# A change to a kernel

A Trainium2 kernel in raw Bass for eight cores. Each change is traced through the code before it is run; then its result is given, and at the end why.

## The inputs

From the reference program:

~~~python
kernel_name = 'mk_decoder_preln_d1_seqx_r4_973a48'
~~~

The reference program's inputs, by name, type and shape, before any split over the cores:

~~~text
x: float32 [8, 512, 256]
ctx_1024: float32 [8, 512, 256]
L0_attn_W_in: float32 [768, 256]
L0_attn_W_out: float32 [256, 256]
L0_attn_f_w1: float32 [2, 64, 1]
L0_attn_f_b1: float32 [2, 64]
L0_attn_f_w2: float32 [2, 256, 64]
L0_attn_f_b2: float32 [2, 256]
L0_xattn_ifgate_w: float32 [16, 768]
L0_xattn_ifgate_b: float32 [16]
L0_xattn_outnorm_w: float32 [256]
L0_ffn_W1: float32 [1024, 256]
L0_ffn_b1: float32 [1024]
L0_ffn_W2: float32 [256, 1024]
L0_ffn_b2: float32 [256]
~~~

## The kernel

This version passes the check below. Parts that the changes do not touch are left out, as marked.

~~~python
from contextlib import ExitStack
import numpy as np
from concourse import mybir
F32 = mybir.dt.float32
F32R = mybir.dt.float32r
BF16 = mybir.dt.bfloat16
ALU = mybir.AluOpType
ACT = mybir.ActivationFunctionType
AX_X = mybir.AxisListType.X
P = 128
CORES = 8
L, D = 512, 256
NT = L // P
KT = D // P
HALF = L // 2
ORDER, HID = 2, 64
NFFT = 2 * L
FJ = 4
WORKED = (1, 0, 2, 3)
MATS = 12
NS = 2 * FJ
FC = NS * P
LN_EPS = 1e-5
NH, DH = 8, 32
HT = P // DH
CAP = 15.0
DEN_EPS, RMS_EPS = 5e-5, 1e-6
V1 = DH + 1
HV = NH * V1
GV = HT * V1
PAIRS = (NT - 1) * NT // 2
NEN = PAIRS + (NT - 1) + NT
NEG = -1e30
FF = 1024
FT = FF // P
Q_EPS = 1e-5
ROUND = 1.5 * 2.0**23
X3_BANKS = ((3, 7), (6, 2))
TWINS = NH // 2
DECAYS = 2 * TWINS
DECAY_BANKS = tuple((3, 7, 6)[n % 3] for n in range(DECAYS))
POOL_DECAYS = (7,)
EXPONENT_MASKED = (2, 6, 7)
BOUND = 1e30
UNFOLDED = (1, 2, 0, 3)
PROJECTED_BANKS = (0, 1, 2, 6)
SCORE_BANKS = (0, 1, 4, 5)
VECTOR_SCORES = (0, 1, 6, 7)
SCALAR_SCORES = (2, 3, 4, 5)
POOL_MASKED = (2, 3)
FF_STEPS = 2 * FT
FF_BANKS = (0, 1, 3, 7)
RESULTS = (slice(0, 2), slice(2, 3), slice(3, 4))
FF_AHEAD = 4
def second_folds(j, cs):
    return ((cs + j) % 2,) if j < FJ // 2 else (0, 1)
def matrix(j, cs):
    return 2 * j + cs if j < FJ // 2 else FJ + 4 * (j - FJ // 2) + 2 * cs
def conv_tokens(t):
    return slice(t * P, (t + 1) * P) if t < NT // 2 else slice((NT - 1 - t) * P, (NT - t) * P)
def gated_tokens(t):
    n = conv_tokens(t)
    return n if t < NT // 2 else slice(L - 1 - n.start, L - 1 - n.stop, -1)
# ... lines 64 to 89 left out
def tables():
# ... lines 91 to 101 left out
    mask = np.tile(np.where(s <= t, 0.0, NEG), (1, 2)).astype(np.float32)
# ... lines 103 to 112 left out
    def __init__(self, eng, sem):
        self.eng, self.sem, self.n = eng, sem, 0
    def mark(self, ins):
        self.n += 1
        ins.then_inc(self.sem, 1)
    def then(self, ins):
        self.mark(ins)
        self.eng.wait_ge(self.sem, self.n)
def decoder_layer(nc, t_in, c_in, out):
    main = ExitStack()
    with main:
        def put(stack, name, shape, dt=F32):
            return stack.enter_context(nc.sbuf_tensor(name, shape, dt))
        def sb(name, shape, dt=F32):
            return put(main, name, shape, dt)
        def sem(name):
            return main.enter_context(nc.semaphore(name))
        bank = [main.enter_context(nc.psum_tensor(f"bank{i}", [P, 512], F32)) for i in range(8)]
# ... lines 131 to 135 left out
        stats = sb("stats", [P, 3, NT, 6])
        mv = sb("mv", [P, 3, NT, 2])
        var = sb("var", [P, 3, NT])
        rstd = sb("rstd", [P, 3, NT])
        half = sb("half", [P, NT])
        rounder = sb("rounder", [P, 1])
        ident = sb("ident", [P, P])
        identb = sb("identb", [P, P], BF16)
        ones = sb("ones", [P, P])
        awake = sb("awake", [P, L], BF16)
        onesrow = sb("onesrow", [NH, L])
        win = sb("win", [P, KT, 3 * D])
        wout = sb("wout", [P, KT, D])
        wg = sb("wg", [P, 6, 2 * NH])
        wkv = sb("wkv", [P, KT, 2 * NH])
        gb = sb("gb", [1, 2 * NH])
        gain = sb("gain", [P, D])
        gain1 = sb("gain1", [P, D])
        b1c = sb("b1c", [P, FT])
        b2c = sb("b2c", [P, D])
        w1n = sb("w1n", [P, KT * FF])
        w2n = sb("w2n", [P, FT * D])
        w1q = sb("w1q", [P, KT * FF], F32R)
        w2q = sb("w2q", [P, FT * D], F32R)
        qsum = sb("qsum", [P, 2])
        qden = sb("qden", [P, 2])
        qrec = sb("qrec", [P, 2])
        ctx = sb("ctx", [P, NT, D])
        k_t = sb("k_t", [P, KT, L])
        k_z = sb("k_z", [P, HT, KT, L])
        cv = sb("cv", [P, NT, NH, V1])
# ... lines 167 to 207 left out
        q_t = put(pb, "q_t", [P, KT, L])
# ... lines 209 to 238 left out
        x3h = put(pc, "x3h", [P, KT, L], F32R)
        x3l = put(pc, "x3l", [P, KT, L], F32R)
        ff = put(pc, "ff", [P, 4, HALF])
        ffh = put(pc, "ffh", [P, 4, HALF], F32R)
        ffl = put(pc, "ffl", [P, 4, HALF], F32R)
        pc.close()
        own_v, own_p = sem("own_v"), sem("own_p")
        s_ldx = [sem(f"s_ldx{i}") for i in range(2)]
        s_ldf, s_ldsum, s_lddif, s_ldw2, s_win, s_fwd, s_inv, s_wout = (sem(n) for n in (
            "s_ldf", "s_ldsum", "s_lddif", "s_ldw2", "s_win", "s_fwd", "s_inv", "s_wout"))
        s_ctx, s_keys, s_gate, s_w1, s_w2, s_late, s_causal, s_cast, s_out = (sem(n) for n in (
            "s_ctx", "s_keys", "s_gate", "s_w1", "s_w2", "s_late", "s_causal", "s_cast", "s_out"))
        s_awake, s_ident, s_kzero = (sem(n) for n in ("s_awake", "s_ident", "s_kzero"))
        s_ldb2, s_ldfs, s_fb0, s_fixed, s_biased = (sem(n) for n in ("s_ldb2", "s_ldfs", "s_fb0", "s_fixed", "s_biased"))
        s_wkv, s_gain, s_floor = sem("s_wkv"), sem("s_gain"), sem("s_floor")
        s_feat, s_silu, s_fold = sem("s_feat"), sem("s_silu"), sem("s_fold")
        s_midp, s_mid, s_fs, s_fsa, s_fsv, s_filt, s_filta = (sem(n) for n in (
            "s_midp", "s_mid", "s_fs", "s_fsa", "s_fsv", "s_filt", "s_filta"))
        s_var, s_rstd = sem("s_var"), sem("s_rstd")
        s_xn, s_tp, s_xt, s_xtv, s_xf = sem("s_xn"), sem("s_tp"), sem("s_xt"), sem("s_xtv"), sem("s_xf")
        s_vp, s_va, s_vv = sem("s_vp"), sem("s_va"), sem("s_vv")
        s_f, s_m, s_fu, s_specc, s_specs, s_first, s_b = (sem(n) for n in (
            "s_f", "s_m", "s_fu", "s_specc", "s_specs", "s_first", "s_b"))
        s_e1, s_e2 = sem("s_e1"), sem("s_e2")
        s_gm, s_gmp, s_vsum, s_v1 = sem("s_gm"), sem("s_gmp"), sem("s_vsum"), sem("s_v1")
        s_g2p, s_g2 = sem("s_g2p"), sem("s_g2")
        s_minus, s_eo, s_v2, s_v2p, s_op, s_res = (sem(n) for n in ("s_minus", "s_eo", "s_v2", "s_v2p", "s_op", "s_res"))
        s_gathered = sem("s_gathered")
        s_qs, s_qp, s_qr, s_qa, s_qc, s_quant = (sem(n) for n in ("s_qs", "s_qp", "s_qr", "s_qa", "s_qc", "s_quant"))
        s_qn, s_qtp, s_qt, s_qtv, s_gp, s_th = (sem(n) for n in ("s_qn", "s_qtp", "s_qt", "s_qtv", "s_gp", "s_th"))
        s_fabs, s_fexp, s_fln, s_gi, s_lsg, s_rowi, s_rowf = (sem(n) for n in (
            "s_fabs", "s_fexp", "s_fln", "s_gi", "s_lsg", "s_rowi", "s_rowf"))
        s_sc, s_sca, s_scv, s_scm, s_aw, s_awh, s_mx, s_ms, s_split, s_aw0 = (sem(n) for n in (
            "s_sc", "s_sca", "s_scv", "s_scm", "s_aw", "s_awh", "s_mx", "s_ms", "s_split", "s_aw0"))
        s_ek, s_ent, s_en, s_vs, s_st, s_bd, s_ip, s_in = (sem(n) for n in (
            "s_ek", "s_ent", "s_en", "s_vs", "s_st", "s_bd", "s_ip", "s_in"))
        s_dx, s_ed, s_pm, s_pmp, s_pv, s_num, s_numa, s_sq, s_ng = (sem(n) for n in (
            "s_dx", "s_ed", "s_pm", "s_pmp", "s_pv", "s_num", "s_numa", "s_sq", "s_ng"))
# ... lines 277 to 280 left out
        def wait_weighed(eng, n):
            pooled = sum(m <= n for m in POOL_DECAYS)
            if pooled:
                eng.wait_ge(s_pmp, pooled)
            eng.wait_ge(s_pm, n + 1 - pooled)
        def wait_scored(eng, h):
            if h in VECTOR_SCORES:
                eng.wait_ge(s_scv, VECTOR_SCORES.index(h) + 1)
            elif h in POOL_MASKED:
                eng.wait_ge(s_scm, POOL_MASKED.index(h) + 1)
            else:
                eng.wait_ge(s_sca, SCALAR_SCORES.index(h) + 1)
        def weighed(n):
            i, h = n // TWINS, 2 * (n % TWINS)
            two, hs = slice(i * HALF, (i + 1) * HALF), slice(h, h + 2)
            return pmat[:, hs, two], sc[:, hs, two], edec[:, hs]
        @block.sync
        def _(sp):
            sp.dma_start(fwb[:].rearrange("p a n -> p (a n)"), t_in["f_wb"].partition_broadcast(P)).then_inc(s_ldf, 16)
            sp.dma_start(time[:], c_in["time"]).then_inc(s_ldf, 16)
            sp.dma_start(sums[:], c_in["sums"]).then_inc(s_ldsum, 16)
            x = t_in["x"].rearrange("(i t p) d -> i p t d", i=2, p=P)
            for i in range(2):
                sp.dma_start(res[:, 2 * i:2 * i + 2], x[i]).then_inc(s_ldx[i], 16)
            sp.dma_start(diffs[:], c_in["diffs"]).then_inc(s_lddif, 16)
            for o in range(ORDER):
                rows = slice(o * HID, (o + 1) * HID)
                sp.dma_start(fw2[rows], t_in["f_w2b"][o, rows]).then_inc(s_ldw2, 16)
            sp.dma_start(win[:], t_in["w_in_t"].rearrange("(k p) n -> p k n", p=P)).then_inc(s_win, 16)
            sp.dma_start(fwd[:], c_in["fwd"]).then_inc(s_fwd, 16)
            sp.dma_start(inv[:], c_in["inv"]).then_inc(s_inv, 16)
            sp.dma_start(w1n[:].rearrange("p (k n) -> p k n", k=KT),
                         t_in["w1_t"].rearrange("(k p) n -> p k n", p=P)).then_inc(s_w1, 16)
            sp.dma_start(w2n[:].rearrange("p (f n) -> p f n", f=FT),
                         t_in["w2_t"].rearrange("(f p) n -> p f n", p=P)).then_inc(s_w2, 16)
            sp.dma_start(wout[:], t_in["w_out_t"].rearrange("(k p) n -> p k n", p=P)).then_inc(s_wout, 16)
            sp.dma_start(wg[:], t_in["gate_t"].rearrange("(k p) n -> p k n", p=P)).then_inc(s_gate, 16)
            sp.dma_start(gb[:], t_in["gate_b"].unsqueeze(0)).then_inc(s_gate, 16)
            sp.dma_start(k_t[:], t_in["ctx_t"].rearrange("(k p) t -> p k t", p=P)).then_inc(s_keys, 16)
            sp.wait_ge(s_kzero, 1)
            for j in range(HT):
                rows = slice(j * DH, (j + 1) * DH)
                sp.dma_start(k_z[rows, j], t_in["ctx_t"].rearrange("(k p) t -> p k t", p=P)[rows]).then_inc(s_keys, 16)
            sp.dma_start(ctx[:], t_in["ctx"].rearrange("(t p) d -> p t d", p=P)).then_inc(s_ctx, 16)
            sp.dma_start(causal[:], c_in["causal"]).then_inc(s_causal, 16)
            sp.dma_start(heads[:], c_in["heads"]).then_inc(s_late, 16)
            sp.dma_start(gain[:], t_in["norm_w"].partition_broadcast(P)).then_inc(s_late, 16)
            sp.dma_start(b2c[:], t_in["b2"].partition_broadcast(P)).then_inc(s_late, 16)
            sp.dma_start(b1c[:], t_in["b1"].rearrange("(f p) -> p f", p=P),
                         allow_slow_non_contiguous=True).then_inc(s_late, 16)
            for i, tiles in enumerate(RESULTS):
                sp.wait_ge(s_ob, i + 1)
                sp.dma_start(out.rearrange("(t p) d -> p t d", p=P)[:, tiles], ob[:, tiles]).then_inc(s_out, 16)
            sp.wait_ge(s_out, 16 * len(RESULTS))
        @block.gpsimd
        def _(pool):
# ... lines 337 to 343 left out
            def inverse_root(n, i, two):
                pool.wait_ge(s_var, n)
                pool.tensor_tensor(rstd[:, i, two], var[:, i, two], half[:, 0:len(range(NT)[two])], ALU.pow).then_inc(s_rstd, 1)
            def spectrum(g):
                pool.wait_ge(s_m, g + 1)
                if g >= 2:
                    pool.wait_ge(s_b, g - 1)
                m = prod[:, g % 2]
                pool.tensor_tensor(spec[:, g % 2, 0], m[:, 0], m[:, 1], ALU.subtract).then_inc(s_specc, 1)
# ... lines 353 to 362 left out
            for j in range(FJ):
                spectrum(j)
            pool.wait_ge(s_gate, 32)
            pool.tensor_tensor(wkv[:], wg[:, KT:2 * KT], wg[:, 2 * KT:3 * KT], ALU.add).then_inc(s_wkv, 1)
            pool.wait_ge(s_gm, 1)
            pool.tensor_tensor(gm[:, 2], eo[:, 0], vg[:, 1, 1], ALU.mult).then_inc(s_gmp, 1)
# ... lines 369 to 374 left out
            pool.wait_ge(s_eo, 3)
            pool.wait_ge(s_g2, KT)
            n, to = conv_tokens(2), gated_tokens(2)
            own.then(pool.tensor_tensor(ypm[:, 1, :, n], eo[:, 0, :, n], eo[:, 1, :, n], ALU.subtract))
# ... lines 379 to 386 left out
            def masked(h):
                pool.wait_ge(s_sca, SCALAR_SCORES.index(h) + 1)
                pool.tensor_tensor(sc[:, h].rearrange("p (c t) -> p c t", c=NT), sc[:, h].rearrange("p (c t) -> p c t", c=NT),
                                   causal[:].unsqueeze(1).to_broadcast([P, NT, P]), ALU.mult).then_inc(s_scm, 1)
            pool.wait_ge(s_causal, 16)
            masked(2)
# ... lines 393 to 403 left out
            def weighted(c):
                i0 = c * (c + 1) // 2
                w = en[:, i0:i0 + c + 1].unsqueeze(3).to_broadcast([P, c + 1, NH, V1])
                pool.tensor_tensor(vs[:, i0:i0 + c + 1], cv[:, 0:c + 1], w, ALU.mult).then_inc(s_vs, 1)
            def weigh_all(n0, n1):
                for n in range(n0, n1):
                    if n in POOL_DECAYS:
                        pool.wait_ge(s_ed, n + 1)
                        wait_scored(pool, 2 * (n % TWINS))
                        wait_scored(pool, 2 * (n % TWINS) + 1)
                        to, score, decay = weighed(n)
                        pool.tensor_tensor(to, score, decay, ALU.mult).then_inc(s_pmp, 1)
# ... lines 416 to 419 left out
            pool.tensor_scalar(floor[:], en[:, PAIRS + NT - 1:NEN], DEN_EPS, None, ALU.add).then_inc(s_floor, 1)
            pool.wait_ge(s_num, 1)
            pool.wait_ge(s_numa, 1)
            pool.tensor_tensor(ng[:, 0:2], num[:, 0:2, :, 0:DH], gain1[:].rearrange("p (h e) -> p h e", h=NH).unsqueeze(1)
                               .to_broadcast([P, 2, NH, DH]), ALU.mult).then_inc(s_ng, 1)
            def residual_bias(i):
                two = slice(2 * i, 2 * i + 2)
                pool.tensor_tensor(rb[:, two], res3[:, two], b2c[:].unsqueeze(1).to_broadcast([P, 2, D]), ALU.add).then_inc(s_rb, 1)
            weigh_all(7, 8)
            inverse_root(5, 2, slice(0, 2))
# ... lines 430 to 434 left out
        def _(act):
            for o in range(ORDER):
                act.dma_start(fb2[:, o], t_in["f_w2b"][o, HID - o * HID].partition_broadcast(P)).then_inc(s_ldb2, 16)
            act.dma_start(fsum[:], c_in["fsum"]).then_inc(s_ldfs, 16)
            act.preload_act_table_set("silu_and_others")
# ... lines 440 to 451 left out
            act.activation(fspec[:, sines:FC:2], bank[0][:, HALF:L:2], ACT.Identity, bias=plus)
            act.activation(fspec[:, sines + 1:FC:2], bank[0][:, HALF + 1:L:2], ACT.Identity, bias=minus_).then_inc(s_fsa, 1)
            act.wait_ge(s_tp, 1)
            act.activation(xn_t[:, 0], bank[3][:], ACT.Copy).then_inc(s_xt, 1)
            def filter_copy(i, n, banks):
                act.wait_ge(s_filt, n)
                for o, where in enumerate(banks):
                    act.activation(filt[:, o, 2 * i:2 * i + 2], bank[where][:].rearrange("p (n d) -> p n d", d=D),
                                   ACT.Copy).then_inc(s_filta, 1)
            def magnitudes(i, wn):
                act.wait_ge((s_w1, s_w2)[i], 16)
                act.activation((ob, rb)[i][:].rearrange("p t d -> p (t d)").bitcast(BF16), wn[:], ACT.Abs, accum_out=qsum[:, i:i + 1]).then_inc(s_qs, 1)
            def values_gate(i, where):
                act.wait_ge(s_vp, i + 1)
                act.activation(vg[:, i // 2, 1], bank[where][:].rearrange("p (a d) -> p a d", a=2),
                               ACT.Copy).then_inc(s_va, 1)
# ... lines 468 to 471 left out
            def gate_copy(k):
                act.wait_ge(s_g2p, k + 1)
                act.activation(g2[:, k], bank[2 + k][:], ACT.Copy).then_inc(s_g2, 1)
            def second_differences(o):
                for pm in range(2):
                    act.wait_ge((s_b if pm else (s_e1, s_e2)[o]), (o + 1) * FJ if pm else 1)
                    if o == 0:
                        act.activation(minus[:, pm], bank[pm][:, D:2 * D], ACT.Copy).then_inc(s_minus, 1)
                    else:
                        act.activation(minus[:, pm].rearrange("p (k n) -> p k n", k=KT),
                                       bank[4 + pm][:].rearrange("p (k s n) -> p k s n", k=KT, s=2)[:, :, 1],
                                       ACT.Copy).then_inc(s_minus, 1)
            def first_slot(o):
                n = WORKED.index(0)
                g = o * FJ + n
                act.wait_ge(s_specc, g + 1)
                act.wait_ge(s_specs, g + 1)
                act.activation(spec[0:1, n % 2], prod[0:1, n % 2, 0:2], ACT.Copy).then_inc(s_first, 1)
            first_slot(0)
            magnitudes(0, w1n)
            second_differences(0)
            gate_copy(0)
            gate_copy(1)
            magnitudes(1, w2n)
            act.activation(identb[:], ident[:], ACT.Copy)
            def scale_round(i, wn):
                act.wait_ge(s_qr, i + 1)
                act.activation(wn[:], wn[:], ACT.Copy, bias=ROUND, scale=qrec[:, i:i + 1]).then_inc(s_qa, 1)
            def take_off(i, wn, wq):
                act.wait_ge(s_qc, i + 1)
                act.activation(wq[:], wn[:], ACT.Identity, bias=rounder[:]).then_inc(s_quant, 1)
            scale_round(0, w1n)
            first_slot(1)
            second_differences(1)
            scale_round(1, w2n)
            take_off(0, w1n, w1q)
            for i, t in enumerate(UNFOLDED):
                act.wait_ge(s_gathered, i + 1)
                act.activation(res2[:, t], bank[PROJECTED_BANKS[i]][:, 0:D], ACT.Copy).then_inc(s_res, 1)
            for i in range(2):
                act.wait_ge(s_qtp, 2 * i + 1)
                act.activation(q_t[:, 0, i * HALF:(i + 1) * HALF], bank[(6, 4)[i]][:, i * HALF:(i + 1) * HALF], ACT.Copy).then_inc(s_qt, 1)
            act.wait_ge(s_gp, 1)
            act.activation(th[:], bank[3][:, 0:NT * 2 * NH].rearrange("p (c n) -> p c n", c=NT), ACT.Tanh, scale=1.0 / CAP).then_inc(s_th, 1)
# ... lines 516 to 518 left out
            act.wait_ge(s_fexp, 1)
            act.activation(fln[:], fexp[:], ACT.Ln, bias=ones[:, 0:1]).then_inc(s_fln, 1)
            def scores(h):
                act.wait_ge(s_sc, h + 1)
                act.activation(sc[:, h], bank[SCORE_BANKS[h % HT]][:], ACT.Copy, scale=float(DH) ** -0.5).then_inc(s_sca, 1)
            scores(2)
            act.wait_ge(s_aw, 1)
            for c in range(2):
                act.activation(aw2[2 * DH * c:2 * DH * c + NH],
# ... lines 528 to 537 left out
            def decays(n):
                act.wait_ge(s_dx, n + 1)
                if n >= TWINS:
                    wait_weighed(act, n - TWINS)
                h = 2 * (n % TWINS)
                act.activation(edec[:, h:h + 2].rearrange("p h t -> p (h t)"), bank[DECAY_BANKS[n]][:], ACT.Exp).then_inc(s_ed, 1)
# ... lines 544 to 556 left out
            def squares(n, tiles):
                if n:
                    act.wait_ge(s_num, n)
                return act.activation(sq[:, tiles], num[:, tiles, :, 0:DH], ACT.Square)
            act.wait_ge(s_pv, 1)
            act.activation(num[:, 0], bank[4][:, 0:HV].rearrange("p (h e) -> p h e", h=NH), ACT.Copy).then_inc(s_numa, 1)
            act.wait_ge(s_numa, 1)
            squares(0, slice(0, 1)).then_inc(s_sq, 1)
            act.wait_ge(s_ent, 2)
# ... lines 566 to 568 left out
            def guess(i):
                two = slice(2 * i, 2 * i + 2)
                act.wait_ge(s_rms, i + 1)
                act.activation(tiny[:, 5, two], tiny[:, 4, two], ACT.Ln).then_inc(s_rln, 1)
                act.wait_ge(s_rln, i + 1)
                act.activation(tiny[:, 6, two], tiny[:, 5, two], ACT.Exp, scale=-0.5).then_inc(s_rf, 1)
# ... lines 575 to 578 left out
            def upper(i):
                two = slice(i * HALF, (i + 1) * HALF)
                for k in range(KT):
                    act.wait_ge(s_xp, 2 * i + k + 1)
                    act.activation(x3h[:, k, two], bank[X3_BANKS[i][k]][:, two], ACT.Copy).then_inc(s_xh, 1)
# ... lines 584 to 588 left out
            for n in range(FF_STEPS):
# ... lines 590 to 596 left out
                if n == 1:
                    guess(1)
                act.activation(ff[:, n % 4], bank[b][:, 0:HALF], ACT.Relu, bias=b1c[:, f:f + 1]).then_inc(s_fr, 1)
        @block.tensor
        def _(pe):
            def stay_awake(n, where):
                for _ in range(n):
                    pe.matmul(bank[where][:], awake[:, 0:P], awake[:], start=True, stop=True)
# ... lines 605 to 610 left out
            last.then_inc(s_fs, 1)
            pe.matmul(bank[2][:, 0:2], feat[:, 4], time[:, 7:9], start=True, stop=True).then_inc(s_midp, 1)
            pe.wait_ge(s_lddif, 16)
            for i in range(2):
                pe.matmul(bank[1][:], fold[:, 1, i], diffs[:, i], start=(i == 0), stop=False, skip_group_check=True)
            nyquist = bank[1][:, HALF:HALF + 2]
            for i in range(2):
                pe.matmul(nyquist, fold[:, 0, i], sums[:, i, L:L + 2], start=False, stop=False, skip_group_check=True)
            pe.matmul(nyquist, feat[:, 4], time[:, 9:11], start=False, stop=True, skip_group_check=True).then_inc(s_fs, 1)
            def filters(i, banks):
                for n in range(2 * i, 2 * i + 2):
                    for o, where in enumerate(banks):
                        rows = slice(o * HID, (o + 1) * HID)
                        last = pe.matmul(bank[where][:, (n % 2) * D:(n % 2 + 1) * D], fspec[rows, n * P:(n + 1) * P], fw2[rows],
                                         start=True, stop=True, tile_position=(rows.start, 0))
                last.then_inc(s_filt, 1)
# ... lines 627 to 649 left out
            def forward(o, n):
                g, j = o * FJ + n, WORKED[n]
                if g >= 2:
                    pe.wait_ge(s_fu, g - 1)
                for cs in (1, 0) if o else (0, 1):
                    if o and n == 0:
                        pe.wait_ge(s_v1, 2 - part(j, cs))
                    folds = second_folds(j, cs)
                    for i, u in enumerate(folds):
                        last = pe.matmul(bank[6 + g % 2][:, cs * D:(cs + 1) * D], fwd[:, matrix(j, cs) + i],
                                         (vf2 if o else vg[:, :, 0])[:, part(j, cs), u], start=(i == 0), stop=(i == len(folds) - 1))
                last.then_inc(s_f, 1)
            def part(j, cs):
                return cs if j < FJ // 2 else 1 - cs
            def backward1(n):
# ... lines 665 to 667 left out
                for cs in range(2) if j < FJ // 2 else (1, 0):
                    pe.wait_ge(s_specs if cs else s_specc, n + 1)
                    for i, u in enumerate(second_folds(j, cs)):
                        last = pe.matmul(bank[part(j, cs)][:, u * D:(u + 1) * D], inv[:, matrix(j, cs) + i],
# ... lines 672 to 676 left out
            def backward2(n):
# ... lines 678 to 680 left out
                for cs in range(2) if j < FJ // 2 else (1, 0):
                    pe.wait_ge(s_specs if cs else s_specc, FJ + n + 1)
                    folds, m = second_folds(j, cs), matrix(j, cs)
                    for k in range(KT):
# ... lines 685 to 691 left out
            def gate2(k):
                for c in range(KT):
                    last = pe.matmul(bank[2 + k][:], win[:, c, 2 * D + k * P:2 * D + (k + 1) * P], xn_t[:, c],
                                     start=(c == 0), stop=(c == KT - 1))
                last.then_inc(s_g2p, 1)
            def magnitude(i, where):
                pe.wait_ge(s_qs, i + 1)
                pe.matmul(bank[where][:, 0:2], ones[:], qsum[:, i:i + 1].to_broadcast([P, 2]), start=True, stop=True).then_inc(s_qp, 1)
            pe.wait_ge(s_va, 2)
            pe.wait_ge(s_vv, 2)
# ... lines 702 to 704 left out
            forward(0, 1)
            filters(1, (2, 3))
            pe.wait_ge(s_filta, 4)
            filters(3, (4, 5))
            pe.wait_ge(s_inv, 16)
            backward1(0)
            forward(0, 2)
            backward1(1)
            forward(0, 3)
            backward1(2)
            backward1(3)
            pe.wait_ge(s_biased, 2 * ORDER)
            gate2(0)
            gate2(1)
            magnitude(0, 4)
            def gates(q, c):
                src, w = (q_t, wg) if q else (k_t, wkv)
                for k in range(KT):
                    last = pe.matmul(bank[3][:, c * 2 * NH:(c + 1) * 2 * NH], src[:, k, c * P:(c + 1) * P], w[:, k],
                                     start=False, stop=(q and k == KT - 1),
                                     skip_group_check=True)
                return last
            pe.wait_ge(s_g2, KT)
            pe.wait_ge(s_wkv, 1)
            pe.wait_ge(s_keys, 16 * (1 + HT))
            pe.wait_ge(s_gate, 32)
            pe.matmul(bank[3][:, 0:NT * 2 * NH], onesrow[0:1, 0:P], gb[0:1].unsqueeze(1).to_broadcast([1, NT, 2 * NH]),
                      start=True, stop=False, skip_group_check=True)
            gates(False, 0)
            forward(1, 0)
            forward(1, 1)
            for c in range(1, NT):
                gates(False, c)
            magnitude(1, 2)
            forward(1, 2)
            pe.wait_ge(s_qr, 1)
            backward2(0)
            forward(1, 3)
            for j in range(1, FJ):
                backward2(j)
            pe.wait_ge(s_wout, 16)
            pe.wait_ge(s_qr, 2)
            pe.wait_ge(s_fu, 2 * FJ)
            for i, t in enumerate(UNFOLDED):
                pe.matmul(bank[PROJECTED_BANKS[i]][:, 0:D], ident[:], res[:, t], start=True, stop=False)
            for i, t in enumerate(UNFOLDED):
                if t == 2:
                    pe.wait_ge(s_v2p, 1)
# ... lines 753 to 755 left out
                    last = pe.matmul(bank[PROJECTED_BANKS[i]][:, 0:D], v2[:, k, t * P:(t + 1) * P], wout[:, k],
                                     start=False, stop=(k == KT - 1))
                last.then_inc(s_op, 1)
            stay_awake(9, 7)
            for i, t in enumerate(UNFOLDED):
                pe.wait_ge(s_qn, i + 1)
                for k in range(KT):
                    last = pe.transpose(bank[(6, 4)[t // 2] + k][:, t * P:(t + 1) * P], qn[:, t, k * P:(k + 1) * P], ident[:])
                    if i >= 2:
                        last.then_inc(s_qtp, 1)
            stay_awake(1, 2)
            for i in range(2):
                pe.wait_ge(s_qt, i + 1)
                pe.wait_ge(s_qtv, i + 1)
                for c in range(2 * i, 2 * i + 2):
                    last = gates(True, c)
            last.then_inc(s_gp, 1)
            def scores(h):
                if h - HT in VECTOR_SCORES:
                    pe.wait_ge(s_scv, VECTOR_SCORES.index(h - HT) + 1)
                elif h >= HT:
                    pe.wait_ge(s_sca, SCALAR_SCORES.index(h - HT) + 1)
                for c in range(NT):
                    t = slice(c * P, (c + 1) * P)
                    last = pe.matmul(bank[SCORE_BANKS[h % HT]][:, t], k_z[:, h % HT, h // HT, t], q_t[:, h // HT, t],
                                     start=True, stop=True)
                last.then_inc(s_sc, 1)
            def rows(src, where):
                for c in range(NT):
                    last = pe.transpose(bank[where][0:NH, c * P:(c + 1) * P], src[:, c], ident[:])
                return last
# ... lines 787 to 792 left out
            pe.wait_ge(s_lsg, 1)
            rows(lsg, 2).then_inc(s_rowf, 1)
            for h in range(3, NH):
                scores(h)
            def decay(n):
                i = n // TWINS
                if n >= 3:
                    pe.wait_ge(s_ed, n - 2)
                if n == 0:
                    pe.wait_ge(s_aw0, 1)
                    pe.wait_ge(s_split, 2)
                for e in range(2):
                    h, out_ = 2 * (n % TWINS) + e, bank[DECAY_BANKS[n]][:, e * HALF:(e + 1) * HALF]
                    if n in EXPONENT_MASKED:
                        pe.matmul(out_, identb[:], mask[:], start=True, stop=False, skip_group_check=True)
                    pe.matmul(out_, aw2[:, i], pick[:, h].rearrange("p c s -> p (c s)"), start=n not in EXPONENT_MASKED, stop=False,
                              skip_group_check=True)
                    last = pe.matmul(out_, pick[:, h, 0], mx2[:, i * HALF:(i + 1) * HALF], start=False, stop=True,
                                     skip_group_check=True)
                last.then_inc(s_dx, 1)
            def remainders(n0, n1):
                for n in range(n0, n1):
                    last = pe.transpose(bank[2][:, n * NH:(n + 1) * NH], ek[:, n], ident[0:NH, 0:NH])
                last.then_inc(s_ent, 1)
            def states(i):
                for k in range(KT):
                    for c in ((0,), (1, 2))[i]:
                        for j in range(c + 1):
                            last = pe.matmul(bank[k][:, c * GV:(c + 1) * GV], ctx[:, j, k * P:(k + 1) * P],
                                             vs[:, c * (c + 1) // 2 + j].rearrange("p h e -> p (h e)")[:, k * GV:(k + 1) * GV],
                                             start=(j == 0), stop=(j == c))
                    last.then_inc(s_st, 1)
            def query_states(i):
                for k in range(KT):
                    pe.wait_ge(s_bd, KT * i + k + 1)
                    for c in ((1,), (2, 3))[i]:
                        last = pe.matmul(bank[k][:, (c - 1) * GV:c * GV], q_t[:, k, c * P:(c + 1) * P], bd[:, k, c - 1],
                                         start=True, stop=True)
                    last.then_inc(s_ip, 1)
            def values(c, hs=range(NH)):
                if c == 2:
                    pe.wait_ge(s_ed, TWINS + 2)
                for h in hs:
                    if h % 2 == 0:
                        wait_weighed(pe, TWINS * (c // 2) + h // 2)
                    last = pe.matmul(bank[(4, 5, 6, 2)[c]][:, h * V1:(h + 1) * V1], pmat[:, h, c * P:(c + 1) * P], cv[:, c, h],
                                     start=True, stop=True)
                if h == NH - 1:
                    last.then_inc(s_pv, 1)
            def tokens_up(i):
                for t in range(2 * i, 2 * i + 2):
                    pe.wait_ge(s_x3, t + 1)
                    for k in range(KT):
                        last = pe.transpose(bank[X3_BANKS[i][k]][:, t * P:(t + 1) * P], x3[:, t, k * P:(k + 1) * P], ident[:])
                        if t % 2 == 1:
                            last.then_inc(s_xp, 1)
            pe.wait_ge(s_cast, 32)
            decay(0)
            decay(1)
            pe.wait_ge(s_ek, 1)
            remainders(0, PAIRS)
            decay(2)
            decay(3)
            decay(4)
            pe.wait_ge(s_ctx, 16)
            pe.wait_ge(s_sca, len(SCALAR_SCORES))
            pe.wait_ge(s_scv, len(VECTOR_SCORES))
            pe.wait_ge(s_vs, 1)
            states(0)
            values(0)
            pe.wait_ge(s_ek, 2)
            remainders(PAIRS, NEN)
            query_states(0)
            decay(5)
            values(1)
            decay(6)
            decay(7)
            pe.wait_ge(s_vs, 3)
            pe.wait_ge(s_in, KT)
            states(1)
            values(2)
            values(3, range(HT))
            query_states(1)
            pe.wait_ge(s_ed, DECAYS)
            tokens_up(0)
            values(3, range(HT, NH))
            def hidden(*tiles):
                for a, part_ in enumerate((x3h, x3l)):
                    for n in tiles:
                        i, f = n // FT, n % FT
                        two = slice(i * HALF, (i + 1) * HALF)
                        if a == 0 and n >= 4:
                            pe.wait_ge(s_fr, n - 3)
                        if f == 0:
                            pe.wait_ge((s_xh, s_xl)[a], (i + 1) * KT)
                        for k in range(KT):
                            last = pe.matmul(bank[FF_BANKS[n % 4]][:, 0:HALF], w1q[:, k * FF + f * P:k * FF + (f + 1) * P],
                                             part_[:, k, two], start=(k == 0 and a == 0), stop=(k == KT - 1 and a == 1))
                        if a == 1:
                            last.then_inc(s_fp, 1)
            def project(n):
                i, f = n // FT, n % FT
                pe.wait_ge(s_fr, n + 1)
                for a in range(2):
                    if a == 1:
                        pe.wait_ge(s_fl, n + 1)
                    for t in range(2):
                        last = pe.matmul(bank[4 + i][:, t * D:(t + 1) * D], (ffh, ffl)[a][:, n % 4, t * P:(t + 1) * P],
                                         w2q[:, f * D:(f + 1) * D], start=(f == 0 and a == 0 and t == 0),
                                         stop=(f == FT - 1 and a == 1), skip_group_check=True)
                last.then_inc(s_fo, 1)
            pe.wait_ge(s_quant, 2)
            pe.wait_ge(s_in, 2 * KT)
            hidden(0, 1)
            hidden(2)
            hidden(3)
            for n in range(FF_AHEAD, FT):
                hidden(n)
                project(n - FF_AHEAD)
            for n in range(FT - FF_AHEAD, FT - 2):
                project(n)
            tokens_up(1)
            project(FT - 2)
            project(FT - 1)
            hidden(FT, FT + 1)
            for n in range(FT + 2, FT + FF_AHEAD):
                hidden(n)
            for n in range(FT + FF_AHEAD, FF_STEPS):
                hidden(n)
                project(n - FF_AHEAD)
            for n in range(FF_STEPS - FF_AHEAD, FF_STEPS):
                project(n)
        @block.vector
        def _(dve):
            own = Own(dve, own_v)
# ... lines 928 to 936 left out
            def aggregate(i, tiles):
                dve.wait_ge(own_v, own.n)
                for t in range(NT)[tiles]:
                    last = dve.bn_aggr(mv[:, i, t], stats[:, i, t])
                own.mark(last)
            def variances(i, tiles):
                dve.tensor_scalar(var[:, i, tiles], mv[:, i, tiles, 1], LN_EPS, None, ALU.add).then_inc(s_var, 1)
            def token_stats(i, src, tiles):
                for t in range(tiles.start, tiles.stop):
                    last = dve.bn_stats(stats[:, i, t], src[:, t])
                own.mark(last)
                aggregate(i, tiles)
                dve.wait_ge(own_v, own.n)
                variances(i, tiles)
            def normalise(n, i, src, dst, done, two):
                dve.wait_ge(s_rstd, n)
                for t in range(NT)[two]:
                    dve.tensor_scalar(dst[:, t], src[:, t], mv[:, i, t, 0:1], rstd[:, i, t:t + 1],
                                      ALU.subtract, ALU.mult).then_inc(done, 1)
# ... lines 956 to 978 left out
            def values_copy(i):
                dve.wait_ge(s_vp, i + 1)
                dve.tensor_copy(vg[:, i // 2, 0], bank[i][:].rearrange("p (a d) -> p a d", a=2)).then_inc(s_vv, 1)
            values_copy(1)
            values_copy(3)
            def biased_cosines():
                dve.wait_ge(s_ldb2, 16 * ORDER)
                dve.wait_ge(s_filt, 3)
                for o in range(ORDER):
                    dve.tensor_tensor(filt[:, o, 2:4], bank[2 + o][:].rearrange("p (n d) -> p n d", d=D),
                                      fb2[:, o:o + 1].to_broadcast([P, 2, D]), ALU.add).then_inc(s_biased, 1)
            def biased_sines():
                dve.wait_ge(s_ldfs, 16)
                dve.wait_ge(s_filt, 4)
                for o in range(ORDER):
                    for n in range(2):
                        last = dve.scalar_tensor_tensor(filt[:, o, FJ + 2 + n], fb2[:, o], fsum[:, n:n + 1],
                                                        bank[4 + o][:, n * D:(n + 1) * D], ALU.mult, ALU.add)
                    last.then_inc(s_biased, 1)
            def products(o, n):
# ... lines 999 to 1012 left out
                m = prod[:, g % 2]
                dve.tensor_tensor(m[:, 0:2], both, filt[:, o, j:j + FJ + 1:FJ], ALU.mult).then_inc(s_m, 1)
                dve.tensor_tensor(m[:, 2], xs, filt[:, o, j], ALU.mult)
                dve.tensor_tensor(m[:, 3], xc, filt[:, o, FJ + j], ALU.mult).then_inc(s_fu, 1)
                dve.wait_ge(s_fu, g + 1)
                if g >= 2:
                    dve.wait_ge(s_b, g - 1)
                dve.tensor_tensor(spec[:, g % 2, 1], m[:, 2], m[:, 3], ALU.add).then_inc(s_specs, 1)
            def scale(i, where):
                dve.wait_ge(s_qp, i + 1)
                own.then(dve.tensor_scalar(qden[:, i:i + 1], bank[where][:, 0:1], 1.0 / (FF * D), Q_EPS, ALU.mult, ALU.add))
                dve.reciprocal(qrec[:, i:i + 1], qden[:, i:i + 1]).then_inc(s_qr, 1)
            def clip(i, wn):
                dve.wait_ge(s_qa, i + 1)
                dve.tensor_scalar(wn[:], wn[:], ROUND + 1.0, ROUND - 1.0, ALU.min, ALU.max).then_inc(s_qc, 1)
            def unfold(plus, minus, near, far):
                own.mark(dve.tensor_tensor(near, plus, minus, ALU.add))
                own.then(dve.tensor_tensor(far, plus, minus, ALU.subtract))
            def unfold_tokens(pm):
                dve.wait_ge(s_minus, pm + 1)
                unfold(bank[pm][:, 0:D], minus[:, pm], eo[:, pm, 0], eo[:, pm, 1])
            def unfold_channels(pm, far):
                n = slice(HALF - 1, P - 1, -1) if far else slice(0, P)
                dve.tensor_tensor(eo[:, pm, :, n], bank[4 + pm][:].rearrange("p (k s n) -> p k s n", k=KT, s=2)[:, :, 0],
                                  minus[:, pm].rearrange("p (k n) -> p k n", k=KT),
                                  ALU.subtract if far else ALU.add).then_inc(s_eo, 1)
            def joined(t):
                n = conv_tokens(t)
                own.mark(dve.tensor_tensor(ypm[:, t // 2, :, n], eo[:, 0, :, n], eo[:, 1, :, n], ALU.add if t < 2 else ALU.subtract))
            def gated(t):
                n, to = conv_tokens(t), gated_tokens(t)
                dve.tensor_tensor(v2[:, :, to], ypm[:, t // 2, :, n], g2[:, :, to], ALU.mult).then_inc(s_v2, 1)
            def fold_again(pm):
                dve.tensor_tensor(vf2[:, pm, 0], eo[:, pm, 0], eo[:, pm, 1], ALU.add)
                dve.tensor_tensor(vf2[:, pm, 1], eo[:, pm, 0], eo[:, pm, 1], ALU.subtract).then_inc(s_v1, 1)
# ... lines 1048 to 1073 left out
            dve.wait_ge(s_minus, 4)
            dve.wait_ge(s_g2, KT)
            unfold_channels(1, True)
            dve.wait_ge(s_eo, 3)
# ... lines 1078 to 1088 left out
            def gather(i):
                t = UNFOLDED[i]
                dve.wait_ge(s_op, i + 1)
                dve.bn_stats(stats[:, 1, t], bank[PROJECTED_BANKS[i]][:, 0:D]).then_inc(s_gathered, 1)
# ... lines 1093 to 1107 left out
            for i in range(2):
                dve.wait_ge(s_qtp, 2 * i + 2)
                dve.tensor_copy(q_t[:, 1, i * HALF:(i + 1) * HALF], bank[(7, 5)[i]][:, i * HALF:(i + 1) * HALF]).then_inc(s_qtv, 1)
            clip(1, w2n)
            def scores(h):
                dve.wait_ge(s_sc, h + 1)
                dve.scalar_tensor_tensor(sc[:, h].rearrange("p (c t) -> p c t", c=NT),
                                         bank[SCORE_BANKS[h % HT]][:].rearrange("p (c t) -> p c t", c=NT), float(DH) ** -0.5,
                                         causal[:].unsqueeze(1).to_broadcast([P, NT, P]), ALU.mult, ALU.mult).then_inc(s_scv, 1)
            dve.wait_ge(s_causal, 16)
            dve.wait_ge(s_th, 1)
# ... lines 1119 to 1145 left out
            def own_heads(i):
                cs = (slice(0, 1), slice(1, 3))[i]
                for k in range(KT):
                    dve.wait_ge(s_st, KT * i + k + 1)
                    dve.tensor_tensor(bd[:, k, cs], bank[k][:, cs.start * GV:cs.stop * GV].rearrange("p (c e) -> p c e", e=GV),
                                      heads[:].unsqueeze(1).to_broadcast([P, cs.stop - cs.start, GV]), ALU.mult).then_inc(s_bd, 1)
            def from_states(i):
                cs = (slice(0, 1), slice(1, 3))[i]
                for k in range(KT):
                    dve.wait_ge(s_ip, KT * i + k + 1)
                    hs = slice(k * HT, (k + 1) * HT)
                    w = en[:, PAIRS + cs.start:PAIRS + cs.stop, hs].unsqueeze(3).to_broadcast([P, cs.stop - cs.start, HT, V1])
                    dve.tensor_tensor(inter[:, cs, hs], bank[k][:, cs.start * GV:cs.stop * GV].rearrange(
                        "p (c h e) -> p c h e", h=HT, e=V1), w, ALU.mult).then_inc(s_in, 1)
                dve.wait_ge(s_in, KT * (i + 1))
            def numerators(c):
                dve.wait_ge(s_pv, c + 1)
                dve.tensor_tensor(num[:, c], bank[(4, 5, 6, 2)[c]][:, 0:HV].rearrange("p (h e) -> p h e", h=NH),
                                  inter[:, c - 1], ALU.add).then_inc(s_num, 1)
            size, den, d2, ms, v, _, y, f = (tiny[:, i] for i in range(8))
            def denominators(two):
                total = num[:, two, :, DH]
                own.then(dve.scalar_tensor_tensor(size[:, two], total, -1.0, total, ALU.mult, ALU.max))
                own.then(dve.scalar_tensor_tensor(den[:, two], size[:, two], DEN_EPS, floor[:, two], ALU.add, ALU.max))
                own.mark(dve.scalar_tensor_tensor(d2[:, two], den[:, two], RMS_EPS, den[:, two], ALU.mult, ALU.mult))
            def mean_squares(i, two):
                left = slice(1, 2) if i == 0 else two
                dve.wait_ge(s_sq, i + 2)
                own.then(dve.tensor_reduce(ms[:, left], sq[:, left], AX_X, ALU.add))
                dve.scalar_tensor_tensor(v[:, two], ms[:, two], 1.0 / DH, d2[:, two], ALU.mult, ALU.add).then_inc(s_rms, 1)
            def refine(i, two):
                dve.wait_ge(s_rf, i + 1)
                own.then(dve.tensor_tensor(ms[:, two], y[:, two], y[:, two], ALU.mult))
                own.then(dve.scalar_tensor_tensor(ms[:, two], ms[:, two], -0.5, v[:, two], ALU.mult, ALU.mult))
                own.then(dve.scalar_tensor_tensor(f[:, two], ms[:, two], 1.5, y[:, two], ALU.add, ALU.mult))
            def add_heads(i, two):
                dve.wait_ge(s_ng, i + 1)
                own.then(dve.tensor_tensor(hout[:, two], ng[:, two], f[:, two].unsqueeze(3).to_broadcast([P, 2, NH, DH]), ALU.mult))
                own.then(dve.tensor_tensor(res3[:, two], res2[:, two], hout[:, two].rearrange("p t h e -> p t (h e)"), ALU.add))
                token_stats(2, res3, two)
            def lower(i):
                two = slice(i * HALF, (i + 1) * HALF)
                for k in range(KT):
                    dve.wait_ge(s_xh, 2 * i + k + 1)
                    dve.tensor_tensor(x3l[:, k, two], bank[X3_BANKS[i][k]][:, two], x3h[:, k, two].bitcast(F32),
                                      ALU.subtract).then_inc(s_xl, 1)
            def hidden_lower(n0, n1):
                for n in range(n0, n1):
                    dve.wait_ge(s_fr, n + 1)
                    dve.tensor_tensor(ffl[:, n % 4], ff[:, n % 4], ffh[:, n % 4].bitcast(F32), ALU.subtract).then_inc(s_fl, 1)
            def result(tiles):
                i = tiles.start // 2
                dve.wait_ge(s_rb, i + 1)
                dve.wait_ge(s_fo, (i + 1) * FT)
                n = slice((tiles.start - 2 * i) * D, (tiles.stop - 2 * i) * D)
                dve.tensor_tensor(ob[:, tiles], rb[:, tiles], bank[4 + i][:, n].rearrange("p (t d) -> p t d", d=D),
                                  ALU.add).then_inc(s_ob, 1)
            low, high = slice(0, 2), slice(2, 4)
            def weigh_all(n0, n1):
                for n in range(n0, n1):
                    if n not in POOL_DECAYS:
                        dve.wait_ge(s_ed, n + 1)
                        wait_scored(dve, 2 * (n % TWINS))
                        wait_scored(dve, 2 * (n % TWINS) + 1)
                        to, score, decay = weighed(n)
                        dve.scalar_tensor_tensor(to, decay, BOUND, score, ALU.min, ALU.mult).then_inc(s_pm, 1)
# ... lines 1212 to 1255 left out
def kernel(x, ctx_1024, L0_attn_W_in, L0_attn_W_out, L0_attn_f_w1, L0_attn_f_b1, L0_attn_f_w2, L0_attn_f_b2,
# ... lines 1257 to 1272 left out
    dram = lambda name, a, kind="ExternalInput": nc.dram_tensor(name, a.shape, mybir.dt.from_np(a.dtype), kind=kind).ap()
    t_in = {n: dram(f"in_{n}_dram", a) for n, a in per_core[0].items()}
    c_in = {n: dram(f"table_{n}_dram", a) for n, a in consts.items()}
    out = nc.dram_tensor("out_0_dram", (L, D), F32, kind="ExternalOutput").ap()
# ... lines 1277 to 1282 left out
~~~

## The check

Each version is built for the chip and then run in the instruction-level simulator with its race detector on. The run must end, and the outputs must be finite and agree with the reference within bounds. A version can fail by a data race, a semaphore race, a deadlock, NaN or inf, wrong values, a read of memory that it has not written, or a refusal by the build. The simulator fills memory that was never written with NaN and refuses most reads of bytes that still belong to an earlier tile. The race detector takes semaphore waits and drains, with what follows from them, as order. Queue order serves between TensorE's matmuls and transposes, except in the row-tile case below; on another engine it does not order a compute instruction's write after an earlier compute instruction's read, whatever the distance. It also counts as data races, when nothing orders them, two engines on one PSUM bank and 32-partition quadrant, reads included; two matmuls from different row tiles of one tiling mode into one bank and quadrant; and two Pool instructions in which different Q7 cores both read or both write the same 16 partitions, the cores being counted from each operand's start partition. A wait on an engine's compute instruction covers its earlier compute instructions. Most reads of SBUF or PSUM bytes last written under another tensor's name are refused, padding included.

## Change 1, to the kernel above

~~~diff
--- before.py
+++ after.py
@@ -148,7 +148,8 @@
         wout = sb("wout", [P, KT, D])
         wg = sb("wg", [P, 6, 2 * NH])
         wkv = sb("wkv", [P, KT, 2 * NH])
-        gb = sb("gb", [1, 2 * NH])
+        gb = sb("gb", [2 * NH, 1])
+        kvt = sb("kvt", [2 * NH, L])
         gain = sb("gain", [P, D])
         gain1 = sb("gain1", [P, D])
         b1c = sb("b1c", [P, FT])
@@ -251,6 +252,7 @@
         s_awake, s_ident, s_kzero = (sem(n) for n in ("s_awake", "s_ident", "s_kzero"))
         s_ldb2, s_ldfs, s_fb0, s_fixed, s_biased = (sem(n) for n in ("s_ldb2", "s_ldfs", "s_fb0", "s_fixed", "s_biased"))
         s_wkv, s_gain, s_floor = sem("s_wkv"), sem("s_gain"), sem("s_floor")
+        s_kvp, s_kvt = sem("s_kvp"), sem("s_kvt")
         s_feat, s_silu, s_fold = sem("s_feat"), sem("s_silu"), sem("s_fold")
         s_midp, s_mid, s_fs, s_fsa, s_fsv, s_filt, s_filta = (sem(n) for n in (
             "s_midp", "s_mid", "s_fs", "s_fsa", "s_fsv", "s_filt", "s_filta"))
@@ -315,7 +317,7 @@
                          t_in["w2_t"].rearrange("(f p) n -> p f n", p=P)).then_inc(s_w2, 16)
             sp.dma_start(wout[:], t_in["w_out_t"].rearrange("(k p) n -> p k n", p=P)).then_inc(s_wout, 16)
             sp.dma_start(wg[:], t_in["gate_t"].rearrange("(k p) n -> p k n", p=P)).then_inc(s_gate, 16)
-            sp.dma_start(gb[:], t_in["gate_b"].unsqueeze(0)).then_inc(s_gate, 16)
+            sp.dma_start(gb[:], t_in["gate_b"].unsqueeze(1), allow_slow_non_contiguous=True).then_inc(s_gate, 16)
             sp.dma_start(k_t[:], t_in["ctx_t"].rearrange("(k p) t -> p k t", p=P)).then_inc(s_keys, 16)
             sp.wait_ge(s_kzero, 1)
             for j in range(HT):
@@ -492,6 +494,9 @@
             second_differences(0)
             gate_copy(0)
             gate_copy(1)
+            act.wait_ge(s_gate, 32)
+            act.wait_ge(s_kvp, 1)
+            act.activation(kvt[:], bank[5][0:2 * NH, :], ACT.Identity, bias=gb[:, 0:1]).then_inc(s_kvt, 1)
             magnitudes(1, w2n)
             act.activation(identb[:], ident[:], ACT.Copy)
             def scale_round(i, wn):
@@ -717,24 +722,25 @@
             gate2(0)
             gate2(1)
             magnitude(0, 4)
-            def gates(q, c):
-                src, w = (q_t, wg) if q else (k_t, wkv)
+            def gates(c):
                 for k in range(KT):
-                    last = pe.matmul(bank[3][:, c * 2 * NH:(c + 1) * 2 * NH], src[:, k, c * P:(c + 1) * P], w[:, k],
-                                     start=False, stop=(q and k == KT - 1),
-                                     skip_group_check=True)
+                    last = pe.matmul(bank[3][:, c * 2 * NH:(c + 1) * 2 * NH], q_t[:, k, c * P:(c + 1) * P], wg[:, k],
+                                     start=False, stop=(k == KT - 1), skip_group_check=True)
                 return last
-            pe.wait_ge(s_g2, KT)
             pe.wait_ge(s_wkv, 1)
             pe.wait_ge(s_keys, 16 * (1 + HT))
-            pe.wait_ge(s_gate, 32)
-            pe.matmul(bank[3][:, 0:NT * 2 * NH], onesrow[0:1, 0:P], gb[0:1].unsqueeze(1).to_broadcast([1, NT, 2 * NH]),
-                      start=True, stop=False, skip_group_check=True)
-            gates(False, 0)
+            for k in range(KT):
+                last = pe.matmul(bank[5][0:2 * NH, :], wkv[:, k], k_t[:, k], start=(k == 0), stop=(k == KT - 1))
+            last.then_inc(s_kvp, 1)
+            pe.wait_ge(s_fu, FJ)
+            stay_awake(4, 7)
             forward(1, 0)
             forward(1, 1)
-            for c in range(1, NT):
-                gates(False, c)
+            pe.wait_ge(s_g2, KT)
+            pe.wait_ge(s_kvt, 1)
+            for c in range(NT):
+                pe.matmul(bank[3][:, c * 2 * NH:(c + 1) * 2 * NH], kvt[:, c * P:(c + 1) * P], ident[0:2 * NH, 0:2 * NH],
+                          start=True, stop=False, skip_group_check=True)
             magnitude(1, 2)
             forward(1, 2)
             pe.wait_ge(s_qr, 1)
@@ -768,7 +774,7 @@
                 pe.wait_ge(s_qt, i + 1)
                 pe.wait_ge(s_qtv, i + 1)
                 for c in range(2 * i, 2 * i + 2):
-                    last = gates(True, c)
+                    last = gates(c)
             last.then_inc(s_gp, 1)
             def scores(h):
                 if h - HT in VECTOR_SCORES:
@@ -846,6 +852,9 @@
                         last = pe.transpose(bank[X3_BANKS[i][k]][:, t * P:(t + 1) * P], x3[:, t, k * P:(k + 1) * P], ident[:])
                         if t % 2 == 1:
                             last.then_inc(s_xp, 1)
+            pe.wait_ge(s_rowf, 1)
+            pe.wait_ge(s_aw, 1)
+            stay_awake(10, 2)
             pe.wait_ge(s_cast, 32)
             decay(0)
             decay(1)
@@ -864,13 +873,18 @@
             remainders(PAIRS, NEN)
             query_states(0)
             decay(5)
+            pe.wait_ge(s_numa, 1)
+            stay_awake(1, 4)
             values(1)
+            stay_awake(1, 4)
             decay(6)
             decay(7)
             pe.wait_ge(s_vs, 3)
             pe.wait_ge(s_in, KT)
             states(1)
+            stay_awake(1, 4)
             values(2)
+            stay_awake(1, 4)
             values(3, range(HT))
             query_states(1)
             pe.wait_ge(s_ed, DECAYS)
@@ -906,9 +920,12 @@
             hidden(0, 1)
             hidden(2)
             hidden(3)
+            pe.wait_ge(s_num, NT - 1)
             for n in range(FF_AHEAD, FT):
                 hidden(n)
                 project(n - FF_AHEAD)
+                if n < FT - 2:
+                    stay_awake(3, 6)
             for n in range(FT - FF_AHEAD, FT - 2):
                 project(n)
             tokens_up(1)
~~~

### Trace

1. Hunks in order.
 - `gb` becomes [16, 1]; new `kvt` is [16, 512] F32, 2 KiB a partition.
 - New semaphores `s_kvp` and `s_kvt`.
 - The `gb` DMA reads `gate_b` as a column.
 - ScalarE, after `gate_copy(1)`: waits `s_gate` 32 and `s_kvp` 1, then writes `kvt` from bank 5 with bias `gb`.
 - TensorE: `gates` loses its key half. A transposed product goes to bank 5 partitions 0:16, followed by a wait on `s_fu` 4 and `stay_awake(4, 7)`. The waits on `s_g2` and `s_kvt` come after `forward(1, 1)`, then four matmuls with `start=True` into bank 3.
 - The second `gates` call drops its flag.
 - `stay_awake(10, 2)` appears behind `s_rowf` 1 and `s_aw` 1.
 - `stay_awake(1, 4)` appears four times, behind `s_numa` 1.
 - A wait on `s_num` 3 is added, with `stay_awake(3, 6)` for n = 4 and 5.

2. Shapes and legality. `wkv[:, k]` is [128, 16] stationary and `k_t[:, k]` is [128, 512] moving. The output is [16, 512] fp32, exactly one 2 KiB bank. ScalarE may read PSUM and write SBUF, and its [16, 1] bias lies on the same 16 partitions as its output. The DMA puts 16 values into `gb[16, 1]`, one per partition, and `act.wait_ge(s_gate, 32)` covers both DMAs on that semaphore. The value `kvt[n, t] = sum wkv*k + gb[n]` is the intended one.

3. Is bank 5 free at that product? Its last printed writer is `filters(3, (4, 5))`. `biased_sines` on VectorE reads it. `pe.wait_ge(s_biased, 2 * ORDER)` wants 4, and the cosines give 2 and the sines 2, so those reads have finished. The next writer is `backward2`, partly left out, whose output `unfold_channels` reads from `bank[4 + pm]`. `backward2(0)` follows `pe.wait_ge(s_kvt, 1)`, which covers the ScalarE read.

4. Can the new ScalarE wait lock? `s_kvp` needs `s_wkv` and `s_keys` 80. Pool gives `s_wkv` after four spectra and `s_gate` 32. The keys need SP and `s_kzero`, whose producer is in left-out lines. TensorE waited for all of these at the same place before. ScalarE has by then issued `magnitudes(0)`, `second_differences(0)` and both gate copies, so `magnitude(0, 4)` and both gate products are served. Nothing printed that TensorE needs up to `s_kvp` comes behind the new ScalarE wait.

5. `stay_awake(4, 7)`: bank 7 holds `forward(0, 3)`, g = 3. The product reading it raises `s_fu` to 4, and `pe.wait_ge(s_fu, FJ)` wants 4. The marked instruction covers VectorE's earlier reads. `forward(1, 1)`, g = 5, later starts afresh in bank 7, in TensorE order.

6. The moved `s_g2` wait. Between the old and new place TensorE writes banks 5, 7, 6 and 7, none of them bank 2 or 3. The writes to bank 3 and then `magnitude(1, 2)` come after `pe.wait_ge(s_g2, KT)`. No overlap with ScalarE's gate copies remains.

7. The four matmuls into bank 3. Each has `kvt[:, c * P:(c + 1) * P]` as a [16, 128] stationary operand and `ident[0:16, 0:16]` moving, so the output is [128, 16] = the transpose of that `kvt` chunk. `s_kvt` 1 covers the bytes. Do the four results survive as partial sums?
 - c = 0: `start=True` clears the bits of bank 3, writes columns 0:16 and sets their bits.
 - c = 1: `start=True` again. The Trainium skill (PSUM) states that `first_mm` clears the bits of the whole 2 KiB bank on every quadrant written, keeping the data. All 128 partitions are written, so the bits of 0:16 go clear and those of 16:32 are set.
 - c = 2 leaves only 32:48 set.
 - c = 3 leaves only 48:64 set.
 The data of all 64 columns is present; the bits of columns 0:48 are clear.

8. Does anything set those bits again before the query half arrives? The next writes are `magnitude(1, 2)` to bank 2, `forward` to 6 and 7, the projections to `PROJECTED_BANKS` 0, 1, 2 and 6, `stay_awake(9, 7)`, transposes to 6, 7, 4 and 5, and `stay_awake(1, 2)`. No printed line touches bank 3. The left-out part of `backward2` belongs to the banks that `unfold_channels` reads.

9. `gates(c)` runs with `start=False`:
 - c = 0, k = 0: columns 0:16, bits clear, so the query product overwrites the key, value and bias sum. k = 1 finds the bits set and adds.
 - c = 1 and c = 2: the same loss.
 - c = 3: columns 48:64 have bits set, so both k add onto the key half. This chunk alone is right.
 The removed code opened the bank once with one 64-column `start=True` matmul and used `start=False` throughout, so its columns kept their bits.

10. Reach of the loss. ScalarE reads `bank[3][:, 0:NT * 2 * NH]` into `th` by Tanh with scale 1/CAP, and `fexp` and `fln` follow. For tokens 0 to 383 both gates lack the context contribution and the bias. The gates set the decays and state weights of every head, so attention changes for nearly all tokens. The values stay finite: the tanh bounds them, and the overwritten numbers are ordinary products.

11. `stay_awake(10, 2)`: bank 2 last held `rows(lsg, 2)`. `s_aw` is raised in left-out lines, so whether it covers every reader of bank 2 cannot be checked here. Its name and its position ahead of `aw2` fit a consumer of those rows, but no printed line shows it. This stays an open possibility, not a finding.

12. `stay_awake(1, 4)`: bank 4 is read by ScalarE into `num[:, 0]` with `s_numa` 1, and TensorE waits for it before the first trip. Earlier score reads are covered by the full `s_sca` and `s_scv` waits. `project(0)` later opens bank 4 itself.

13. `stay_awake(3, 6)`: `numerators(2)` reads bank 6. VectorE gives `s_num` for c = 1 to 3, reaching 3 = NT - 1, which covers it. The decay reads of bank 6 are covered by `s_ed` 8. `tokens_up(1)`, which also uses bank 6, comes later. Could the wait lock? Four hidden steps are already issued. ScalarE's `guess(1)` at n = 1 itself needs `s_rms` 2, which needs all numerators, so VectorE produces them without any hidden step from 4 on.

14. Weighing. The certain fault is the repeated `start=True` in bank 3, which no semaphore affects and which is the same on every schedule. The bank 2 question rests on unseen lines and ranks below it. The forecast is a run that ends with finite outputs that differ from the reference.

Verdict before the run: it gives wrong values (chance of passing: 4 in 100).

### Result

The version produced NaN or inf.

~~~text
NonfiniteError: dt.float32@bank3_set:[[512, 128], [1, 512]]_acted has 20 nonfinite elements, 0.030517578125%
~~~

## Trying a fix

Steps 7 to 9 found the fault: repeated `start=True` costs columns 0:48 their key half and bias. The message's 20 nonfinite elements of `bank3` likely come from `Exp` over an unmasked decay (0 or 3), its exponents now too large. Only c = 0 may clear the bits.

~~~diff
--- before.py
+++ after.py
@@ -741,5 +741,5 @@
             for c in range(NT):
                 pe.matmul(bank[3][:, c * 2 * NH:(c + 1) * 2 * NH], kvt[:, c * P:(c + 1) * P], ident[0:2 * NH, 0:2 * NH],
-                          start=True, stop=False, skip_group_check=True)
+                          start=(c == 0), stop=False, skip_group_check=True)
             magnitude(1, 2)
             forward(1, 2)
~~~

The matmul for c = 0 clears the bits of bank 3. The other three find their columns clear, overwrite the old gate data and set their bits, so every query product adds. No count or space changes. The remaining risk is a fault behind the NaN: a reader of bank 2 beside `stay_awake(10, 2)`, or a lock at the `s_numa` wait, both resting on left-out lines. Chance of passing: 85 in 100.

The patched version passed the check.

The run confirms that one clearing matmul in bank 3 removes the nonfinite values and brings the outputs within bounds; the patched version was not run on a chip. It does not show which decay overflowed; decay 0 or 3 was an inference, and the forecast's two risks guessed at left-out lines. The patch cures the fault, adds no wait and gives up no part of the change. The `stay_awake` hunks were not tested alone.

## Why change 1 failed

The rule is from the Trainium skill's PSUM page: `first_mm` clears the `has_written` bits of the whole bank on the quadrants written, and a later matmul without it overwrites where the bit is clear. Before the change, one 64-column matmul opened the bank. On a chip an inf from decay 0 or 3 would meet `BOUND` with `ALU.min`, but the lost terms would still give wrong numbers, since the bit rule is measured on trn2.

The trace in hindsight. Steps 7 to 9 found the cause; step 10 went wrong: "The values stay finite: the tanh bounds them, and the overwritten numbers are ordinary products." It followed the gates only as far as the tanh and assumed that a bounded gate gives a finite exponential. The tanh bounds each token's gate, not the exponent that reaches `ACT.Exp`. Printed code shows the danger: `EXPONENT_MASKED = (2, 6, 7)` leaves five decays without the `NEG` mask before Exp, and VectorE's product uses `decay, BOUND, score, ALU.min`, a clamp against overflowing decays. Following the gate values to `decays(n)` would have shown that a nonfinite Exp result could stop the run before any output comparison. Exact overflow needs the input values, but the risk was visible. Step 14's forecast of finite outputs repeats that error. Step 10's "nearly all tokens" stands: 384 of 512 lose the terms directly, and the last 128 use states built from earlier chunks. Step 11's bank 2 question is settled as far as the check goes: the patched version keeps `stay_awake(10, 2)` and met no race there, though the lines that order the readers are not printed.

To carry over. When several partial sums share a PSUM bank and are completed later with `start=False`, check that no matmul with `start=True` reaches that bank and quadrant while one of those sums still awaits an add. Then follow the wrong sums to every Exp they reach, not only to the first bounded function, before choosing between wrong values and inf.
